# A change to a kernel

A Trainium2 kernel in raw Bass. Each change is traced through the code before it is run; then its result is given, and at the end why.

## The inputs

The reference program's inputs, by name, type and shape:

~~~text
x: float32 [2, 2048, 512]
ctx_1024: float32 [2, 77, 512]
L0_attn_Wz: float32 [4, 512, 128]
L0_attn_bz: float32 [4, 128]
L0_attn_Wh: float32 [4, 512, 128]
L0_attn_bh: float32 [4, 128]
L0_attn_Wg: float32 [512, 512]
L0_attn_bg: float32 [512]
L0_xattn_Wq: float32 [512, 512]
L0_xattn_bq: float32 [512]
L0_xattn_Wk: float32 [512, 512]
L0_xattn_bk: float32 [512]
L0_xattn_Wv: float32 [512, 512]
L0_xattn_bv: float32 [512]
L0_xattn_Wo: float32 [512, 512]
L0_xattn_bo: float32 [512]
L0_ffn_gate_W: float32 [512, 4]
L0_ffn_gate_b: float32 [4]
L0_ffn_W1: float32 [4, 512, 512]
L0_ffn_b1: float32 [4, 512]
L0_ffn_g1: float32 [4, 512]
L0_ffn_be1: float32 [4, 512]
L0_ffn_W2: float32 [4, 512, 512]
L0_ffn_b2: float32 [4, 512]
L0_ffn_g2: float32 [4, 512]
L0_ffn_be2: float32 [4, 512]
~~~

## The kernel

This version passes the check below. Parts that the changes do not touch are left out, as marked.

~~~python
from contextlib import ExitStack
import numpy as np
import concourse.bass as bass
from concourse import mybir
F32, F32R, I32 = mybir.dt.float32, mybir.dt.float32r, mybir.dt.int32
ACT = mybir.ActivationFunctionType
ALU = mybir.AluOpType
AX = mybir.AxisListType
P = 128
B, S, D = 2, 2048, 512
T = B * S
KC = D // P
CH = 512
TPC = CH // P
NCH = T // CH
NT = T // P
CPB = S // CH
NH, DH = 16, 32
HPG = P // DH
SK = 77
GK = HPG * SK
NE = 4
EPS = 1e-5
# ... lines 24 to 29 stand in the diff
PLANNED = max(EARLY, NSLOT - EARLY)
FRONT = 18
HI, LO = 0, 1
SQ = 32
ROUTE_CHOSEN, ROUTE_COUNTED, ROUTE_SHIFTED, ROUTE_WEIGHED, NROUTE = 7, 11, 13, 21, 28
TERMS = ((HI, HI), (HI, LO), (LO, HI))
ROW_BZ, ROW_BH, ROW_BG, ROW_BQ, ROW_BK, ROW_G1, ROW_BE1 = 0, 4, 8, 12, 16, 20, 36
NROWS = 52
TABW = NE * REG // P
def need(engine, semaphore, value):
    if isinstance(value, int) and value <= 0:
        return
    engine.wait_ge(semaphore, value)
def need_alone(engine, semaphore, value, passed):
    need(engine, semaphore, value)
    engine.sem_inc(passed, 1)
def decoder_layer(nc, io, out, scratch_kind="Internal"):
    ctx = ExitStack()
    with ctx:
        def sb(name, shape, dt):
            return ctx.enter_context(nc.sbuf_tensor(name, shape, dt))
        def sem(name):
            return ctx.enter_context(nc.semaphore(name))
        def sems(names):
            return [sem(n) for n in names.split()]
        def dram(name, shape, dt):
            return nc.dram_tensor(name, shape, dt, kind=scratch_kind).ap()
# ... lines 57 to 67 left out
        R = sb("operands", [P, 136 * KB_], F32R)
# ... lines 69 to 124 left out
        tile_slots = f_at(24, 2 * NSLOT).bitcast(I32).rearrange("p (i w) -> p i w", w=2)
# ... lines 126 to 130 left out
        before = sb("before", [P, P], F32)
# ... lines 132 to 157 left out
        counts = sb("counts", [P, TPC + 1, NE], F32)
        pos = sb("positions", [P, TPC, NE], F32)
        kval = sb("kth_value", [P, 2, 2, TPC], F32)
        slot_ix = [sb(f"slot_rows{i}", [P, 2, TPC], I32) for i in range(2)]
        payload = [sb(f"slot_payload{i}", [P, TPC, 2, 2], I32) for i in range(2)]
        base_scale = sb("base_scale", [P, TPC], F32)
        base_shift = sb("base_shift", [P, TPC], F32)
        plan_e = sb("plan_experts", [P, NSLOT + 3], I32)
        plan_row = sb("plan_rows", [P, NSLOT], I32)
        plan_around = sb("plan_arounds", [P, (NSLOT + 1) // 2], I32)
        warm = sb("table_warm", [P, 1], F32)[:, :]
        tile_no = sb("tile_numbers", [P, PLANNED], F32)
        tile_ge = sb("tile_behind", [P, NE - 1, PLANNED], F32)
        tile_e = sb("tile_experts", [P, PLANNED], F32)
        tile_row = sb("tile_rows", [P, PLANNED], F32)
        tile_int = sb("tile_ints", [P, PLANNED], I32)
        total = sb("expert_totals", [P, NE], F32)
        total_i = sb("expert_total_ints", [P, NE], I32)
        tiles = sb("expert_tiles", [P, NE], F32)
        taken = sb("expert_tiles_taken", [P, NE], F32)
        first = sb("expert_first_tile", [P, NE], F32)
        jump = sb("expert_row_jump", [P, NE], F32)
        gix = [sb(f"gather_rows{i}", [P, 1], I32) for i in range(2)]
        six = [sb(f"scatter_rows{i}", [P, 1], I32) for i in range(2)]
        c_st = sb("moe_stats", [P, 2, 6], F32)
        c_mv = sb("moe_mean_var", [P, 2, 2], F32)
# ... lines 184 to 189 stand in the diff
        st1 = sb("ln1_stats", [P, TPC, 6], F32)
        mv1 = sb("ln1_mean_var", [P, TPC, 2], F32)
        ve1 = sb("ln1_var_eps", [P, TPC], F32)
        rs1 = sb("ln1_rstd", [P, TPC], F32)
        st2 = sb("ln2_stats", [P, TPC, 6], F32)
        mv2 = sb("ln2_mean_var", [P, TPC, 2], F32)
        mean2 = sb("ln2_mean", [P, NT], F32)
        ve2 = sb("ln2_var_eps", [P, NT], F32)
        rs2 = sb("ln2_rstd", [P, NT], F32)
        ps = ctx.enter_context(nc.psum_tensor("banks", [P, 8, CH], F32))
        mm_bank = [ps[:, i, :] for i in (2, 3)]
        s_banks = ps[:, 4:8, 0:GK]
        t_bank = [ps[:, i, :] for i in (0, 1)]
        z_bank = [ps[:, i, :] for i in (2, 3)]
        h_bank = [ps[:, i, :] for i in (4, 5)]
        g_bank = [ps[:, i, :] for i in (6, 7)]
        k_bank = z_bank + g_bank[::-1]
        cx_bank, m1_bank, m2_bank = ([ps[:, i, :] for i in pair] for pair in ((4, 5), (6, 3), (1, 7)))
        ch_bank, wb_bank, tail_bank = (ps[:, i, :] for i in (2, 0, 7))
        (const_ready, prow_in, ptr_done, pcol_ready, ctx_in, wk_in, wv_in, wz_in, wh_in, wg_in,
         w_hi, w_lo, ctxT_done, ctxT_hi, ctxT_lo, k_done, k_hi, k_lo, v_done, v_ready,
         zero_out, v_out, kzero, k_placed, pool_step, dve_passed, pool_passed) = sems(
            "const_ready prow_in ptr_done pcol_ready ctx_in wk_in wv_in wz_in wh_in wg_in "
            "w_hi w_lo ctxT_done ctxT_hi ctxT_lo k_done k_hi k_lo v_done v_ready "
            "zero_out v_out kzero k_placed pool_step dve_passed pool_passed")
        (x_in, ln1_stat, ln1_aggr, ln1_eps, ln1_rstd, xn_ready, a_t_done, xnT_hi, a_t_read, z_done,
         h_done, z_ready, b_ready, a_ready, h_ready, carry_ready, hT_hi, hT_lo, g_done, gate_ready, gh_ready,
         x1_out, ln2_stat, ln2_aggr, ln2_eps, ln2_rstd, split_hi, split_lo, split_out) = sems(
            "x_in ln1_stat ln1_aggr ln1_eps ln1_rstd xn_ready a_t_done xnT_hi a_t_read z_done "
            "h_done z_ready b_ready a_ready h_ready carry_ready hT_hi hT_lo g_done gate_ready gh_ready "
            "x1_out ln2_stat ln2_aggr ln2_eps ln2_rstd split_hi split_lo split_out")
        (consts_done, gw_in, bo_in, x1_in, v_in, mask_ready, x1n_ready, x1b_ready, b_t_done, x1T_hi, features_read,
         mm_done, mm_read, qT_hi, s_done, s_read, shift_ready, p_rec, p_ready, pT_by_act, pT_by_dve, outT_hi,
         ln3_stat, ln3_aggr, ln3_eps, ln3_rstd, xf_ready, base_scaled, base_ready, route, route_exp,
         scattered, scattered_aside, prefill_ready, prefill_out) = sems(
            "consts_done gw_in bo_in x1_in v_in mask_ready x1n_ready x1b_ready b_t_done x1T_hi features_read "
            "mm_done mm_read qT_hi s_done s_read shift_ready p_rec p_ready pT_by_act pT_by_dve outT_hi "
            "ln3_stat ln3_aggr ln3_eps ln3_rstd xf_ready base_scaled base_ready route route_exp "
# ... lines 228 to 237 stand in the diff
        gix_ready, six_ready, xf_filled = sems("gix_ready six_ready xf_filled")
        late_in, late_hi, late_lo = sems("late_in late_hi late_lo")
        gathered = [sem(f"gathered{i}") for i in range(2)]
        added = [sem(f"added{i}") for i in range(2)]
        split_in = [sem(f"split_in{i}") for i in range(2)]
        xf_out = [sem(f"xf_out{i}") for i in range(TPC)]
        base_out = [sem(f"base_out{i}") for i in range(2)]
        def t_group(c):
            return 0 if isinstance(c, int) and c == 0 else 8 * c - 4
        def tg_group(c):
            return 8 * (NCH - 1) + 4 if isinstance(c, int) and c == NCH - 1 else 8 * c + 8
        A_T_GROUPS = 8 * NCH
        T_ORDER = "p00 p01 p02 p03 x0 x1 x2 x3 p10 p11 p12 p13 p20 p21 p22 p23 p30 p31 p32 p33".split()
        MM_ORDER = "o0 o1 o2 r o3 v0 q0 v1 q1 q2 v2 q3 g v3".split()
        T_FIRST = T_ORDER
        MM_FIRST = "v0 q0 v1 q1 q2 v2 q3 v3".split()
        T_LAST = "p00 p01 p02 p03 p10 p11 p12 p13 p20 p21 p22 p23 xf0 xf1 p30 p31 p32 p33 xf2 xf3".split()
        MM_LAST = "o0 o1 r v0 o2 v1 o3 v2 v3 g".split()
        LEAD = {id(T_ORDER): "x0 x1 x2 x3".split(), id(MM_ORDER): "q0 q1 q2 q3".split()}
        FIRST = {id(T_ORDER): T_FIRST, id(MM_ORDER): MM_FIRST}
        LAST = {id(T_ORDER): T_LAST, id(MM_ORDER): MM_LAST}
        TAIL = {id(T_ORDER): "xf0 xf1 xf2 xf3".split(), id(MM_ORDER): "o0 o1 o2 o3 r".split()}
        def groups_of(order, c):
            if isinstance(c, int) and not 1 <= c < NCH - 1:
                named = LEAD if c < 0 else FIRST if c == 0 else LAST if c == NCH - 1 else TAIL
                return [(g, i % 2) for i, g in enumerate(named[id(order)])]
# ... lines 264 to 312 left out
        def tiles_of(engine, tile):
# ... lines 314 to 322 left out
            for i in range(FRONT):
                tile(i // 2, i % 2, lambda: by_tile(i), NSLOT - 1 - i)
            engine.wait_ge(plan_ready, 2)
            with engine.Fori(FRONT // 2, (NSLOT - 5) // 2) as n:
                held = []
                for u in range(2):
                    tile(n, u, lambda: by_pair(n, held, u), NSLOT)
            for i in range(NSLOT - 5, NSLOT):
                if i % 2 == 0:
                    held = []
                tile(i // 2, i % 2, lambda: by_pair(i // 2, held, i % 2), NSLOT - 1 - i)
# ... lines 334 to 337 left out
        def _(sp):
# ... lines 339 to 355 left out
            for hl in range(HPG):
                rows = slice(hl * DH, (hl + 1) * DH)
# ... lines 358 to 374 left out
            def load_late(c, first):
                need(sp, late_lo, c)
                src = io["L0_xattn_Wo" if first else "L0_xattn_Wq"].rearrange("(k p) f -> k p f", p=P)
                k = c if first else c - KC
                sp.dma_start(w_late, src[k] if isinstance(c, int) else src[bass.ds(k, 1)].rearrange(
                    "k p f -> p (k f)")).then_inc(late_in, 16)
            def a_chunk(c, first):
                for n in range(4):
                    if n == 1:
                        load_late(c, first)
# ... lines 385 to 444 left out
            def store_base(c, j, rows=None):
                t = 4 * c + j
                need(sp, base_ready, t + 1)
                sp.dma_start(out_v[t] if isinstance(t, int) else out_v[bass.ds(t, 1)].rearrange("n p f -> p (n f)"),
                             base[:, j % 2] if rows is None else rows).then_inc(base_out[j % 2], 16)
# ... lines 450 to 501 left out
            def load_slot_pairs(first, end):
                for n in range(first, end):
# ... lines 504 to 555 left out
            with sp.Fori(EARLY // 2, NSLOT // 2) as n:
                for u in range(2):
                    load_slots(n, u)
            load_slots(NSLOT // 2, 0)
            sp.wait_ge(added[0], 16 * ((NSLOT + 1) // 2))
            sp.wait_ge(added[1], 16 * (NSLOT // 2))
        @block.tensor
        def _(pe):
            def product(dst, terms, n_k, stationary, moving, part=None):
                last = None
                for t, (a, b) in enumerate(terms):
                    for k in range(n_k):
                        if part is not None and t * n_k + k not in part:
# ... lines 569 to 625 left out
            def t_free(c, name):
                before_c, group = group_before(c, name)
                if group is None:
# ... lines 629 to 933 left out
            def hidden_in(i, u):
                pe.wait_ge(n1_ready, i + 1)
                need(pe, hl_ready, i)
                for k in range(KC):
                    last = nc.tensor.transpose(ch_bank[:, k * P:(k + 1) * P], n1[u][:, k * P:(k + 1) * P], ident[:, :])
                last.then_inc(ch_done, 1)
            def second_product(i, u, e, between=None):
                pe.wait_ge(experts_ready, 2 * e + 2)
                pe.wait_ge(m2_filled, i + 1)
                pe.wait_ge(hh_ready, i + 1)
                expert_product(m2_bank[u], e, 1, hTc, (0, 1))
                pe.wait_ge(hl_ready, i + 1)
                if between is not None:
                    hidden_in(*between)
                expert_product(m2_bank[u], e, 1, hTc, (2,)).then_inc(m2_done, 1)
# ... lines 949 to 951 left out
            def c_tile(n, u, coming, after):
                i = 2 * n + u
                early = i if isinstance(i, int) else FRONT
                if after >= 2:
                    hidden_in(i, u)
                if after >= 3:
                    rows_in(n + 1 + u, 1 - u)
                if early == 0:
# ... lines 960 to 962 left out
                if early == 1:
                    pe.wait_ge(tail_pos_read, 1)
                    prime(m2_bank[1])
                experts = coming()
                if after >= 2:
                    first_product(i + 2, u, experts[4])
                second_product(i, u, experts[2], (i + 1, 1 - u) if 1 <= after < 3 else None)
                if early == 0:
# ... lines 971 to 991 left out
        def _(act):
# ... lines 993 to 1015 left out
            for m in range(KC):
                act.wait_ge(k_done, m + 1)
                nc.scalar.activation(kT[:, HI, :, m, :], k_bank[m][:, 0:B * SK].rearrange("p (b s) -> p b s", b=B),
                                     ACT.Identity, bias=pcol[:, ROW_BK + m:ROW_BK + m + 1]).then_inc(k_hi, 1)
# ... lines 1020 to 1032 left out
            def late_part(w, a, c, first):
                k = c if first else c - KC
                return w[:, a, k, :] if isinstance(c, int) else w[:, a, bass.ds(k, 1), :].rearrange("p k f -> p (k f)")
            def late_weight_hi(c, first):
                act.wait_ge(late_in, 16 * (c + 1))
                hi_part(late_part(wo if first else wq, HI, c, first), w_late, 1.0 if first else Q_SCALE).then_inc(late_hi, 1)
            def a_chunk(c, early, first=False, last=False):
                for m in range(KC):
# ... lines 1041 to 1045 left out
                    nc.scalar.activation(za[:, m % 2, :], z_bank[m % 2], ACT.Sigmoid,
                                         bias=pcol[:, ROW_BZ + m:ROW_BZ + m + 1]).then_inc(z_ready, 1)
                    if first and m == 2:
                        act.wait_ge(zero_out, 32)
                    if last and m == 2:
                        late_weight_hi(c, early)
                    if m == (2 if first else 1) or m == 3:
                        split_piece_hi(c, m // 2 if m == 3 else 0)
                h_hi(c, KC - 1)
                for m in range(KC):
# ... lines 1056 to 1062 left out
                    nc.scalar.activation(gate[:, m % 2, :], g_bank[m % 2], ACT.Sigmoid,
                                         bias=pcol[:, ROW_BG + m:ROW_BG + m + 1]).then_inc(gate_ready, 1)
                    if m == 2 or (m == 3 and not last):
                        split_piece_hi(c, m)
                if not last:
                    late_weight_hi(c, early)
            a_chunk(0, True, first=True)
# ... lines 1070 to 1074 left out
            def q_hi(c, m):
                act.wait_ge(mm_done, mm_num(c - 1, f"q{m}") + 1)
                nc.scalar.activation(qT[:, HI, m, :], mb(c - 1, f"q{m}"), ACT.Identity,
                                     bias=pcol[:, ROW_BQ + m:ROW_BQ + m + 1]).then_inc(qT_hi, 1)
            def exp_scores(c, m, tiles):
# ... lines 1080 to 1087 left out
                for j in tiles:
                    for hl in range(HPG):
                        keys, at = slice(hl * SK, (hl + 1) * SK), slice(HPG * j + hl, HPG * j + hl + 1)
                        nc.scalar.activation(pb[m % 2][:, j, keys], s_banks[:, j, keys], ACT.Exp,
                                             bias=nmax[:, m % 2, at], scale=-1.0,
# ... lines 1093 to 1108 left out
            def base_row(c, j):
                act.wait_ge(base_scaled, 2 * c + j // 2 + 1)
                need(act, base_out[j % 2], 16 * (2 * c + j // 2))
                nc.scalar.activation(base[:, j % 2, :], slot3(c)[:, j, :], ACT.Identity, scale=base_scale[:, j:j + 1],
                                     bias=base_shift[:, j:j + 1]).then_inc(base_ready, 1)
            def base_in_place(c, j):
                act.wait_ge(base_scaled, 2 * c + j // 2 + 1)
                act.wait_ge(xf_ready, 4 * c + j + 1)
                nc.scalar.activation(slot3(c)[:, j, :], slot3(c)[:, j, :], ACT.Identity, scale=base_scale[:, j:j + 1],
                                     bias=base_shift[:, j:j + 1]).then_inc(base_ready, 1)
# ... lines 1119 to 1227 left out
            act.wait_ge(g_done, KC * NCH)
            hi_part(ident_r, ident[:, :]).then_inc(mask_ready, 1)
            hi_part(mask_r.rearrange("p (h s) -> p h s", h=HPG),
                    causal[:, :].unsqueeze(1).to_broadcast([P, HPG, SK])).then_inc(mask_ready, 1)
            q_hi(0, 0)
            nc.scalar.activation(warm, ident[:, 0:1], ACT.Exp)
            split_piece_hi(NCH - 1, 3)
            q_hi(0, 1)
            for j in range(TPC):
                exp_scores(0, 0, (j,))
            q_hi(0, 2)
            exp_scores(0, 1, (0,))
            q_hi(0, 3)
            exp_scores(0, 1, (1,))
            first_turn()
            b_turn(1, back2=False)
            with act.Fori(2, NCH - 1) as c:
                b_turn(c)
            def row_of(rows, e):
                return rows[:, bass.ds(e, 1), :].rearrange("p e f -> p (e f)")
            def rows_hi(i, u):
                act.wait_ge(cx_done, i + 1)
                need(act, m1_done, i)
                hi_part(xT[:, HI].rearrange("p k t -> p (k t)"), cx_bank[u]).then_inc(cx_hi, 1)
            def fill_first(i, u, e):
                need(act, n1_ready, i - 1)
                nc.scalar.activation(m1_bank[u], row_of(b1_rows, e), ACT.Copy).then_inc(m1_filled, 1)
# ... lines 1255 to 1267 stand in the diff
            def weighed_be2(n, u, e):
                act.wait_ge(slots_in[u], 16 * (n + 1))
                need(act, y2_ready, 2 * n + u)
                nc.scalar.activation(wb_bank, row_of(be2_rows, e), ACT.Copy,
                                     scale=tile_slots[:, bass.ds(2 * n + u, 1), 1].bitcast(F32)).then_inc(wb_ready, 1)
            def hidden_norm(i, u):
                act.wait_ge(nm_ready, i + 1)
                need(act, ch_done, i - 1)
                nc.scalar.activation(n1[u], m1_bank[u], ACT.Identity, scale=c_rs[:, 0:1],
                                     bias=c_nm[:, 0:1]).then_inc(n1_ready, 1)
            def c_tile(n, u, coming, after):
                i = 2 * n + u
                early = i if isinstance(i, int) else FRONT
                experts = coming()
                if after >= 2:
                    fill_first(i + 2, u, experts[4])
                if early < 2:
                    hidden(i, experts[2])
# ... lines 1286 to 1292 stand in the diff
                        act.wait_ge(xf_out[j], 16 * NCH)
                    act.dma_start(be2_rows, io["L0_ffn_be2"].rearrange("e f -> (e f)").partition_broadcast(P).rearrange(
                        "p (e f) -> p e f", e=NE)).then_inc(be2_in, 16)
                if early == 1:
                    route_weights(NCH - 1)
                    act.wait_ge(be2_in, 16)
                if early >= 1:
                    weighed_be2(*((n, 0) if u else (n - 1, 1)), experts[1])
                if after >= 1:
                    hidden_norm(i + 1, 1 - u)
                if after >= 3:
                    rows_hi(i + 3, 1 - u)
                if 1 <= early < 3:
                    base_in_place(NCH - 1, early + 1)
            last_turn(NCH - 1)
            route_weights(NCH - 2)
            act.wait_ge(b1_in, 16)
            act.wait_ge(plan_ready, 1)
            act.wait_ge(primed, 1)
            fill_first(0, 0, expert_at(act, 0))
            for j in range(2, TPC):
                base_in_place(NCH - 2, j)
            for j in range(2):
                base_in_place(NCH - 1, j)
            rows_hi(1, 1)
            act.wait_ge(primed, 2)
            fill_first(1, 1, expert_at(act, 1))
            hidden_norm(0, 0)
            rows_hi(2, 0)
# ... lines 1322 to 1327 stand in the diff
            def lo_part(dst, src, hi):
                return V.tensor_tensor(dst, src, hi.bitcast(F32), ALU.subtract)
            V.memset(zeros_r[:, :].bitcast(F32), 0.0)
            V.memset(carry[:, :, :], 0.0).then_inc(kzero, 1)
            dve.wait_ge(ptr_done, 1)
            after_q = ROW_BQ + KC
            V.tensor_copy(pcol[:, 0:ROW_BQ], g_bank[0][:, 0:ROW_BQ])
            V.tensor_scalar(pcol[:, ROW_BQ:after_q], g_bank[0][:, ROW_BQ:after_q], Q_SCALE, None, ALU.mult)
            V.tensor_copy(pcol[:, after_q:], g_bank[0][:, after_q:NROWS]).then_inc(pcol_ready, 1)
            for half_k in range(2):
                dve.wait_ge(ctxT_hi, half_k + 1)
                lo_part(ctxT[:, LO, 2 * half_k:2 * half_k + 2, :],
                        t_bank[half_k][:, 0:2 * B * SK].rearrange("p (k n) -> p k n", k=2),
                        ctxT[:, HI, 2 * half_k:2 * half_k + 2, :]).then_inc(ctxT_lo, 1)
            def w_low(n, w, raw):
                dve.wait_ge(w_hi, n)
                lo_part(w[:, LO], raw, w[:, HI]).then_inc(w_lo, 1)
            w_low(1, wk, raw_wk)
            def xr(c, j):
                return ring[:, c % 3, j] if isinstance(c, int) else ring[:, bass.ds(c % 3, 1), j].rearrange(
                    "p r f -> p (r f)")
            def ln1_stats(c):
                need(dve, xn_ready, 4 * c)
                need_alone(dve, x_in, 16 * (c + 1), dve_passed)
                for j in range(TPC):
                    V.bn_stats(st1[:, j, :], xr(c, j)).then_inc(ln1_stat, 1)
                need_alone(dve, ln1_stat, 4 * (c + 1), dve_passed)
# ... lines 1355 to 1358 left out
                V.tensor_scalar_add(ve1[:, :], mv1[:, :, 1], EPS).then_inc(ln1_eps, 1)
# ... lines 1360 to 1399 left out
            def ln2_means(c):
# ... lines 1401 to 1406 left out
                V.tensor_scalar_add(ve2[:, t], mv2[:, :, 1], EPS).then_inc(ln2_eps, 1)
# ... lines 1408 to 1426 left out
            def late_weight_lo(c, first):
                dve.wait_ge(late_hi, c + 1)
                k = c if first else c - KC
                hi, lo = ((wo if first else wq)[:, a, k, :] if isinstance(c, int) else
                          (wo if first else wq)[:, a, bass.ds(k, 1), :].rearrange("p k f -> p (k f)") for a in (HI, LO))
                V.scalar_tensor_tensor(lo, w_late, 1.0 if first else Q_SCALE, hi.bitcast(F32), ALU.mult,
                                       ALU.subtract).then_inc(late_lo, 1)
            def a_chunk(c, early, first=False, ahead=2):
                for m in range(KC):
                    if first and m == 1:
# ... lines 1437 to 1440 left out
                    if first and m == 1:
                        ln1_stats(1)
                    if m == (2 if first else 1):
                        split_piece_lo(c, 0)
                    if first and m == 2:
                        ln1_apply(1)
                    if m < 2 and not first:
                        x1_rows(c - 1, 2 * m)
                        x1_rows(c - 1, 2 * m + 1)
                    if m == 2 and not first:
                        ln2_means(c - 1)
                    if m == 2 and not ahead:
                        late_weight_lo(c, early)
# ... lines 1454 to 1466 left out
                for m in (2, 3):
                    if first and m == 2:
# ... lines 1469 to 1476 left out
                if ahead:
                    late_weight_lo(c, early)
# ... lines 1479 to 1498 left out
            for q in range(P // SQ):
                rows = slice(q * SQ, (q + 1) * SQ)
# ... lines 1501 to 1505 left out
            a_chunk(0, True, first=True)
# ... lines 1507 to 1516 left out
            def max_scores(c, m, i):
                n = 4 * c + m
                pair, heads = slice(2 * i, 2 * i + 2), slice(2 * HPG * i, 2 * HPG * (i + 1))
# ... lines 1520 to 1524 left out
            def invert_sums(c, m):
# ... lines 1526 to 1528 left out
                V.reciprocal(srec[:, m % 2, :], ssum[:, m % 2, :]).then_inc(p_rec, 1)
# ... lines 1530 to 1551 left out
            def ln3_pair(c, i):
# ... lines 1553 to 1557 left out
                V.tensor_scalar_add(ve3[:, 2 * i:2 * i + 2], mv3[:, 2 * i:2 * i + 2, 1], EPS).then_inc(ln3_eps, 1)
            def ln3_scales(c, i):
                dve.wait_ge(ln3_rstd, 2 * c + i + 1)
                pair = slice(2 * i, 2 * i + 2)
# ... lines 1562 to 1597 left out
            def choose(c, at, parts=range(2)):
                other = gs[:, :, :].unsqueeze(2).to_broadcast([P, TPC, NE, NE])
                own = gs[:, :, :].unsqueeze(3).to_broadcast([P, TPC, NE, NE])
                if 0 in parts:
                    if at is None:
# ... lines 1603 to 1632 left out
            def weigh(c, parts=range(3)):
# ... lines 1634 to 1637 left out
                if 1 in parts:
# ... lines 1639 to 1642 left out
                    step(V.reciprocal(grec[:, 1, :], grec[:, 0, :]))
# ... lines 1644 to 1651 left out
            def slots(c, at, name="r", aside=0, parts=range(3)):
                if 0 in parts:
                    if at is None:
# ... lines 1655 to 1686 left out
            def first_tiles(experts):
                for e in experts:
                    if e == 0:
                        plan_step(V.memset(first[:, 0:1], 0.0))
                    else:
                        plan_step(V.tensor_tensor(first[:, e:e + 1], first[:, e - 1:e], tiles[:, e - 1:e], ALU.add))
# ... lines 1693 to 1705 left out
            def plan_rows(count, e):
                number, rows = tile_no[:, 0:count], tile_row[:, 0:count]
                plan_step(V.tensor_scalar(tile_ge[:, e - 1, 0:count], number, first[:, e:e + 1], None, ALU.is_ge))
                plan_step(V.scalar_tensor_tensor(rows, tile_ge[:, e - 1, 0:count], jump[:, e - 1:e], rows,
                                                 ALU.mult, ALU.add))
            def plan_experts(at, count, part):
                experts, rows = tile_e[:, 0:count], tile_row[:, 0:count]
                if part == 0:
                    plan_step(V.tensor_tensor(experts, tile_ge[:, 0, 0:count], tile_ge[:, 1, 0:count], ALU.add))
                    plan_step(V.tensor_tensor(experts, experts, tile_ge[:, 2, 0:count], ALU.add))
                else:
                    plan_step(V.tensor_copy(plan_e[:, at:at + count], experts))
                    plan_step(V.tensor_copy(plan_row[:, at:at + count], rows))
            def plan_early(part):
# ... lines 1720 to 1731 left out
                if part == 3:
                    plan_step(V.tensor_scalar(taken[:, :], first[:, :], -1.0, float(EARLY), ALU.mult, ALU.add))
                    plan_step(V.tensor_scalar(taken[:, :], taken[:, :], 0.0, None, ALU.max))
                    plan_step(V.tensor_tensor(taken[:, :], taken[:, :], tiles[:, :], ALU.min))
            def plan_late(part):
                count = NSLOT - EARLY
# ... lines 1738 to 1752 left out
            def pack_plan(part):
                pairs = plan_around[:, 1:(NSLOT + 1) // 2]
                behind = NSLOT - 2
                if part == 0:
                    plan_step(V.memset(plan_e[:, NSLOT:], 0))
                    plan_step(V.tensor_copy(pairs, plan_e[:, 0:behind:2]))
                for k in ((1,), (2, 3), (4, 5))[part]:
                    plan_step(V.scalar_tensor_tensor(pairs, plan_e[:, k:behind + k:2], float(NE ** k), pairs,
# ... lines 1761 to 1945 left out
            ln2_means(NCH - 1)
            max_scores(0, 1, 0)
            invert_sums(0, 0)
            q_lo(0, 2)
            dve.wait_ge(gw_in, 16 * (2 + KC))
            first_turn()
            b_turn(1, back2=False)
            b_turn(2)
            with dve.Fori(3, EARLY_CH + 1) as c:
                b_turn(c)
            b_turn(EARLY_CH + 1, totals=True)
            b_turn(EARLY_CH + 2, planned=True)
            def row_of(rows, e):
                return rows[:, bass.ds(e, 1), :].rearrange("p e f -> p (e f)")
            def rows_lo(i, u):
                dve.wait_ge(cx_hi, i + 1)
                lo_part(xT[:, LO].rearrange("p k t -> p (k t)"), cx_bank[u],
                        xT[:, HI].rearrange("p k t -> p (k t)")).then_inc(cx_lo, 1)
            def statistics(i, which, src, ready, stat):
                need_alone(dve, ready, i + 1, dve_passed)
                V.bn_stats(c_st[:, which, :], src).then_inc(stat, 1)
            def moments(i, which, stat, aggr):
                need_alone(dve, stat, i + 1, dve_passed)
                V.bn_aggr(c_mv[:, which, :], c_st[:, which, :]).then_inc(aggr, 1)
            def add_eps(i, first, second):
                if first:
                    dve.wait_ge(c1_aggr, i + 2)
# ... lines 1973 to 1979 stand in the diff
                V.tensor_copy(gix[u][:, :], tile_slots[:, bass.ds(2 * n + u, 1), 0]).then_inc(gix_ready, 1)
            def norm_shift(i):
                dve.wait_ge(c_rstd, i + 1)
                V.scalar_tensor_tensor(c_nm[:, 0:1], c_mv[:, 0, 0:1], -1.0, c_rs[:, 0:1], ALU.mult,
                                       ALU.mult).then_inc(nm_ready, 1)
            def hidden_lo(i):
                dve.wait_ge(hh_ready, i + 1)
                lo_part(hTc[:, LO].rearrange("p k t -> p (k t)"), ch_bank,
                        hTc[:, HI].rearrange("p k t -> p (k t)")).then_inc(hl_ready, 1)
            def out_factor(n, u):
                i = 2 * n + u
                dve.wait_ge(c_rstd, i + 3 + (isinstance(i, int) and i >= NSLOT - 3))
                dve.wait_ge(slots_in[u], 16 * (n + 1))
                V.tensor_tensor(c_a[:, 0:1], c_rs[:, 1:2], tile_slots[:, bass.ds(i, 1), 1].bitcast(F32),
                                ALU.mult).then_inc(scale_ready, 1)
            def out_shift(n, u, e):
                V.scalar_tensor_tensor(v2, m2_bank[u], c_mv[:, 1, 0:1], row_of(g2_rows, e), ALU.subtract,
                                       ALU.mult).then_inc(v2_ready, 1)
            def out_rows(n, u):
                i = 2 * n + u
                need(dve, added[u], 16 * n)
                dve.wait_ge(scale_ready, i + 1)
                V.tensor_copy(six[u][:, :], tile_slots[:, bass.ds(i, 1), 0]).then_inc(six_ready, 1)
                dve.wait_ge(v2_ready, i + 1)
                dve.wait_ge(wb_ready, i + 1)
                V.scalar_tensor_tensor(y2[u], v2, c_a[:, 0:1], wb_bank, ALU.mult, ALU.add).then_inc(y2_ready, 1)
            def c_tile(n, u, coming, after):
# ... lines 2007 to 2014 stand in the diff
                    dve.wait_ge(g2_in, 16)
                if early >= 1:
                    statistics(i - 1, 1, m2_bank[1 - u], m2_done, c2_stat)
# ... lines 2018 to 2029 stand in the diff
                    out_factor(*last)
                route_between(early)
                hidden_lo(i)
                if early == 0:
                    dve.wait_ge(tail_gate_done, 1)
                    biased_scores(NCH - 1, tail_bank).then_inc(tail_gate_read, 1)
                    choose(NCH - 1, None)
                    count(NCH - 1)
                if early >= 1:
                    out_rows(*last)
                if after >= 2:
                    statistics(i + 2, 0, m1_bank[u], m1_done, c1_stat)
                    moments(i + 2, 0, c1_stat, c1_aggr)
                if after >= 3:
                    rows_lo(i + 3, 1 - u)
                route_behind(early)
            def route_between(tile):
                if tile == 1:
                    weigh(NCH - 1, (0,))
                if tile == 2:
                    weigh(NCH - 1, (2,))
                if tile == 3:
                    slots(NCH - 1, None, aside=1, parts=(1,))
                if 4 <= tile < 10:
                    plan_late(2 * (tile - 4))
                if 10 <= tile < 12:
# ... lines 2056 to 2074 left out
            x2_rows(last, tail, 2)
            ln3_scales(last, 0)
            for j in range(2):
                ln3_apply(last, tail, j)
            x2_rows(last, tail, 3)
            ln3_pair(last, 1)
            read_positions(tail)
            gather_rows(2, 0)
            ln3_scales(last, 1)
            for j in range(2, TPC):
                ln3_apply(last, tail, j)
            rows_lo(1, 1)
            statistics(0, 0, m1_bank[0], m1_done, c1_stat)
            moments(0, 0, c1_stat, c1_aggr)
            add_eps(-1, True, False)
            for j in range(2):
                xf_features(last, tail, j)
            norm_shift(0)
            for j in range(2, TPC):
                xf_features(last, tail, j)
            statistics(1, 0, m1_bank[1], m1_done, c1_stat)
            moments(1, 0, c1_stat, c1_aggr)
            slots(last - 1, tail)
            rows_lo(2, 0)
            plan_early(3)
            tiles_of(dve, c_tile)
            i = NSLOT - 1
# ... lines 2102 to 2115 stand in the diff
            G.memset(tie[:, :, :], 0.0)
            for e in range(NE):
                G.memset(region0[:, e:e + 1], float(e * REG))
            G.iota(tok_i[:, :], pattern=[[SQ, TPC]], base=0, channel_multiplier=1)
            G.iota(tile_int[:, :], pattern=[[1, PLANNED]], base=0, channel_multiplier=0)
            G.iota(tab0[:, :, 0], pattern=[[1, TABW]], base=0, channel_multiplier=TABW)
            G.memset(ident[:, :], 0.0).then_inc(pool_step, 1)
            pool.wait_ge(pool_step, 1)
            G.affine_select(out=ident[:, :], in_=ident[:, :], compare_op=ALU.not_equal, fill=1.0, base=0,
                            pattern=[[-1, P]], channel_multiplier=1).then_inc(const_ready, 1)
            G.memset(kblk[:, :, :, :, :].rearrange("p a b m g -> p (a b m g)").bitcast(F32), 0.0).then_inc(pool_step, 1)
            for e in range(1, NE):
                G.memset(tie[:, e, 0:e], 1.0)
            G.affine_select(out=causal[:, :], in_=causal[:, :], compare_op=ALU.is_ge, fill=MASKED, base=0,
                            pattern=[[-1, SK]], channel_multiplier=1)
            G.affine_select(out=before[:, :], in_=before[:, :], compare_op=ALU.is_gt, fill=0.0, base=0,
                            pattern=[[1, P]], channel_multiplier=-1).then_inc(consts_done, 1)
            def ln1_pow(c):
                pool.wait_ge(ln1_eps, c + 1)
                need(pool, xn_ready, 4 * c)
                G.tensor_tensor(rs1[:, :], ve1[:, :], half[:, 0:TPC], ALU.pow).then_inc(ln1_rstd, 1)
            def ln2_pow(c):
                t = bass.ds(4 * c, 4)
                pool.wait_ge(ln2_eps, c + 1)
                G.tensor_tensor(rs2[:, t], ve2[:, t], half[:, 0:TPC], ALU.pow).then_inc(ln2_rstd, 1)
            ln1_pow(0)
            pool.wait_ge(kzero, 1)
            pool.wait_ge(w_hi, 4)
            G.dma_start(xf_d[T:T + P, :], zeros_r[:, 0:D].bitcast(F32)).then_inc(zero_out, 16)
            G.dma_start(out[T:T + P, :], zeros_r[:, 0:D].bitcast(F32)).then_inc(zero_out, 16)
# ... lines 2146 to 2153 left out
            def add_bo(c, js):
                for j in js:
                    need_alone(pool, x1n_ready, 4 * c + j + 1, pool_passed)
                    G.tensor_tensor(slot3(c)[:, j, :], slot3(c)[:, j, :], bo_rows, ALU.add).then_inc(x1b_ready, 1)
            def normalise(c, m):
                pool.wait_ge(p_rec, 4 * c + m + 1)
                p3 = pb[m % 2].rearrange("p j (h s) -> p (j h) s", h=HPG)
                G.tensor_tensor(p3, p3, srec[:, m % 2, :].unsqueeze(2).to_broadcast([P, TPC * HPG, SK]),
                                ALU.mult).then_inc(p_ready, 1)
            def ln3_pow(c, i):
                pool.wait_ge(ln3_eps, 2 * c + i + 1)
                need(pool, xf_ready, 4 * (c - 1) + 2 * i + 2)
                pair = slice(2 * i, 2 * i + 2)
                G.tensor_tensor(rs3[:, pair], ve3[:, pair], half[:, 0:2], ALU.pow).then_inc(ln3_rstd, 1)
            def scatter(c, j, aside=0, ks=range(2)):
                need_alone(pool, route, NROUTE * (c + 1), pool_passed)
                for k in ks:
                    G.indirect_dma_start(slots_d, bass.IndirectOffsetOnAxis(slot_ix[aside][:, k, j:j + 1], 0),
# ... lines 2172 to 2212 left out
            def gather(n, u):
                i = 2 * n + u
                need(pool, cx_done, i - 1)
                need(pool, gathered[u], 16 * n)
                need_alone(pool, gix_ready, i + 1, pool_passed)
                G.indirect_dma_start(xg[u], None, xf_d, bass.IndirectOffsetOnAxis(gix[u][:, 0:1], 0)).then_inc(
                    gathered[u], 16)
            def widen_gate(wide, narrow):
                G.memset(wide[:, :, NE:SQ], 0.0)
                G.tensor_copy(wide[:, :, 0:NE], narrow[:, :, :]).then_inc(pool_step, 1)
            pool.wait_ge(prefill_out, 16)
            pool.wait_ge(gw_in, 16 * (2 + KC))
            pool.wait_ge(g_done, KC * NCH)
            widen_gate(wide_gate_p, gate_wp)
            b_turn(0, back=False, back3=False)
            b_turn(1, back3=False)
            b_turn(2, back3=False)
            with pool.Fori(3, NCH - 1) as c:
                b_turn(c)
            for j in range(TPC):
                pool.wait_ge(xf_out[j], 16 * EARLY_CH)
            last_turn(NCH - 1)
            def add_out(n, u):
                i = 2 * n + u
                need(pool, added[1 - u], 16 * (n + u))
                need(pool, y2_ready, i + 1)
                need_alone(pool, six_ready, i + 1, pool_passed)
# ... lines 2240 to 2246 stand in the diff
                G.tensor_tensor(c_rs[:, which], c_ve[:, which], half[:, which], ALU.pow).then_inc(c_rstd, 1)
            def c_tile(n, u, coming, after):
                i = 2 * n + u
# ... lines 2250 to 2260 stand in the diff
                    scatter(last - 1, early // 2, ks=(early % 2,))
                elif early < 16:
                    scatter(last, (early - 8) // 2, aside=1, ks=(early % 2,))
                if early >= 1:
                    add_out(*((n, 0) if u else (n - 1, 1)))
            last = NCH - 1
            gather(1, 0)
            for j in range(2):
                scatter(last - 2, j, aside=1)
            ln3_pow(last, 0)
            for j in range(2, TPC):
                scatter(last - 2, j, aside=1)
            gather(1, 1)
            ln3_pow(last, 1)
            rstd(-1, True, False)
            for i in range(2):
# ... lines 2277 to 2283 stand in the diff
    from concourse.bass_utils import run_bass_kernel_spmd
    nc = bacc.Bacc("TRN2", target_bir_lowering=False, num_devices=1)
    arrays = {f"in_{name}": np.ascontiguousarray(array) for name, array in inputs.items()}
    io = {name: nc.dram_tensor(f"in_{name}", arrays[f"in_{name}"].shape, mybir.dt.from_np(arrays[f"in_{name}"].dtype),
                               kind="ExternalInput").ap() for name in inputs}
    out = nc.dram_tensor("out", [T + P, D], F32, kind="ExternalOutput").ap()
    decoder_layer(nc, io, out)
    result = run_bass_kernel_spmd(nc, [arrays], core_ids=[0]).results[0]["out"]
    return result[:T].reshape(B, S, D)
~~~

## The check

Each version is built for the chip and then run in the instruction-level simulator with its race detector on. The run must end, and the outputs must be finite and agree with the reference within bounds. A version can fail by a data race, a semaphore race, a deadlock, NaN or inf, wrong values, a read of memory that it has not written, or a refusal by the build. The simulator fills memory that was never written with NaN and refuses most reads of bytes that still belong to an earlier tile.

## Change 1, to the kernel above

~~~diff
--- before.py
+++ after.py
@@ -24,6 +24,7 @@
 MASKED = 2.0 ** 99
 Q_SCALE = -float(DH) ** -0.5
 NSLOT = 2 * T // P + NE - 1
+ROOTS_FROM = 2
 REG = (T // P + NE + 2) * P
 EARLY_CH = NCH - 4
 EARLY = 2 * EARLY_CH * TPC - (NE - 1)
@@ -184,6 +185,7 @@
         c_ve = sb("moe_var_eps", [P, 2], F32)
         c_rs = sb("moe_rstd", [P, 2], F32)
         c_nm = sb("moe_shift", [P, 1], F32)
+        eps = sb("eps", [P, 1], F32)
         c_a = sb("moe_scale", [P, 1], F32)
         pcol = sb("param_cols", [P, NROWS], F32)
         carry = sb("carry", [P, KC, NCH + B + 1], F32)
@@ -228,10 +230,10 @@
             "scattered scattered_aside prefill_ready prefill_out")
         xf_back, xf_turned = sems("xf_back xf_turned")
         (b1_in, b2_in, g2_in, be2_in, tail_gate_done, tail_gate_read, tail_pos_done, tail_pos_read, plan, plan_ready, experts_ready, cx_done, cx_hi, cx_lo, primed, m1_filled, m1_done,
-         ch_done, relu_done, hh_ready, hl_ready, m2_filled, m2_done, c1_stat, c1_aggr, c2_stat, c2_aggr, c_eps, c_rstd,
+         ch_done, relu_done, hh_ready, hl_ready, m2_filled, m2_done, c1_stat, c1_aggr, c2_stat, c2_aggr, c_dev, c_rstd,
          nm_ready, n1_ready, scale_ready, v2_ready, wb_ready, y2_ready) = sems(
             "b1_in b2_in g2_in be2_in tail_gate_done tail_gate_read tail_pos_done tail_pos_read plan plan_ready experts_ready cx_done cx_hi cx_lo primed m1_filled m1_done "
-            "ch_done relu_done hh_ready hl_ready m2_filled m2_done c1_stat c1_aggr c2_stat c2_aggr c_eps c_rstd "
+            "ch_done relu_done hh_ready hl_ready m2_filled m2_done c1_stat c1_aggr c2_stat c2_aggr c_dev c_rstd "
             "nm_ready n1_ready scale_ready v2_ready wb_ready y2_ready")
         w_in = [sem(f"w_in{i}") for i in range(2 * NE)]
         slots_in = [sem(f"slots_in{i}") for i in range(2)]
@@ -1255,13 +1257,25 @@
             def fill_second(i, u, e):
                 need(act, v2_ready, i - 1)
                 nc.scalar.activation(m2_bank[u], row_of(b2_rows, e), ACT.Copy).then_inc(m2_filled, 1)
-            def hidden(i, e):
+            def deviations(i, first, second):
+                if first:
+                    act.wait_ge(c1_aggr, i + 2)
+                if second:
+                    act.wait_ge(c2_aggr, i)
+                act.wait_ge(c_rstd, i + 1)
+                which = slice(0 if first else 1, 2 if second else 1)
+                nc.scalar.activation(c_ve[:, which], c_mv[:, which, 1], ACT.Sqrt, bias=eps[:, 0:1]).then_inc(c_dev, 1)
+            def hidden(i, e, after=None):
+                if after == 1:
+                    deviations(i, True, False)
                 act.wait_ge(ch_done, i + 1)
                 for k in range(KC):
                     at = slice(k * P, (k + 1) * P)
                     nc.scalar.activation(ch_bank[:, at], ch_bank[:, at], ACT.Relu,
                                          scale=pcol[:, bass.ds(e * KC + (ROW_G1 + k), 1)],
                                          bias=pcol[:, bass.ds(e * KC + (ROW_BE1 + k), 1)]).then_inc(relu_done, 1)
+                if after is not None:
+                    deviations(i + (after < 2), after >= 2, True)
                 need(act, m2_done, i)
                 act.wait_ge(relu_done, KC * (i + 1))
                 hi_part(hTc[:, HI].rearrange("p k t -> p (k t)"), ch_bank).then_inc(hh_ready, 1)
@@ -1286,7 +1300,7 @@
                     act.wait_ge(primed, 3 + early)
                 fill_second(i, u, experts[2])
                 if early >= 2:
-                    hidden(i, experts[2])
+                    hidden(i, experts[2], after)
                 if early == 0:
                     act.wait_ge(b_t_done, t_num(NCH, "xf3") + 1)
                     for j in range(TPC):
@@ -1322,6 +1336,7 @@
             act.wait_ge(b2_in, 16)
             tiles_of(act, c_tile)
             weighed_be2((NSLOT - 1) // 2, (NSLOT - 1) % 2, expert_at(act, NSLOT - 1))
+            deviations(NSLOT + 1, False, True)
         @block.vector
         def _(dve):
             V = nc.vector
@@ -1973,7 +1988,13 @@
                 if second:
                     dve.wait_ge(c2_aggr, i)
                 which = slice(0 if first else 1, 2 if second else 1)
-                V.tensor_scalar_add(c_ve[:, which], c_mv[:, which, 1], EPS).then_inc(c_eps, 1)
+                V.tensor_scalar_add(c_ve[:, which], c_mv[:, which, 1], EPS).then_inc(c_dev, 1)
+            def inverse(i, first, second):
+                dve.wait_ge(c_dev, i + 2)
+                if first:
+                    need(dve, n1_ready, i + 1)
+                which = slice(0 if first else 1, 2 if second else 1)
+                V.reciprocal(c_rs[:, which], c_ve[:, which]).then_inc(c_rstd, 1)
             def gather_rows(n, u):
                 need(dve, gathered[u], 16 * n)
                 dve.wait_ge(slots_in[u], 16 * (n + 1))
@@ -2007,8 +2028,6 @@
                 i = 2 * n + u
                 last = (n, 0) if u else (n - 1, 1)
                 early = i if isinstance(i, int) else FRONT
-                if after == 1:
-                    add_eps(i, True, False)
                 if early == 1:
                     dve.wait_ge(tail_pos_done, 1)
                     shifted_positions(tail_bank, True).then_inc(tail_pos_read, 1)
@@ -2018,12 +2037,16 @@
                     expert = coming()[1]
                     moments(i - 1, 1, c2_stat, c2_aggr)
                 if after == 1:
+                    inverse(i, True, False)
                     norm_shift(i + 1)
-                add_eps(i, after >= 2, early >= 1)
+                if early < ROOTS_FROM:
+                    add_eps(i, after >= 2, early >= 1)
                 if after >= 5:
                     gather_rows(n + 2 + u, 1 - u)
                 if early >= 1:
                     out_shift(*last, expert)
+                if early >= ROOTS_FROM:
+                    inverse(i + (after < 2), after >= 2, True)
                 if after >= 2:
                     norm_shift(i + 1)
                 if early >= 1:
@@ -2102,14 +2125,15 @@
             expert = expert_at(dve, i)
             statistics(i, 1, m2_bank[i % 2], m2_done, c2_stat)
             moments(i, 1, c2_stat, c2_aggr)
-            add_eps(i + 1, False, True)
             out_shift(i // 2, i % 2, expert)
+            inverse(NSLOT + 1, False, True)
             out_factor(i // 2, i % 2)
             out_rows(i // 2, i % 2)
         @block.gpsimd
         def _(pool):
             G = nc.gpsimd
             G.memset(half[:, :], -0.5)
+            G.memset(eps[:, :], EPS)
             G.memset(causal[:, :], 0.0)
             G.memset(before[:, :], 1.0)
             G.memset(ones[:, :], 1.0)
@@ -2240,7 +2264,7 @@
                 G.indirect_dma_start(out, bass.IndirectOffsetOnAxis(six[u][:, 0:1], 0), y2[u], None,
                                      compute_op=ALU.add).then_inc(added[u], 16)
             def rstd(i, first, second):
-                pool.wait_ge(c_eps, i + 2)
+                pool.wait_ge(c_dev, i + 2)
                 if first:
                     need(pool, n1_ready, i + 1)
                 which = slice(0 if first else 1, 2 if second else 1)
@@ -2250,11 +2274,8 @@
                 early = i if isinstance(i, int) else FRONT
                 if early == 0:
                     gather(2, 0)
-                if after == 1:
-                    rstd(i, True, False)
-                    rstd(i + 1, False, True)
-                else:
-                    rstd(i + (after < 1), after >= 2, early >= 1)
+                if early < ROOTS_FROM:
+                    rstd(i, True, early >= 1)
                 if after >= 5:
                     gather(n + 2 + u, 1 - u)
                 if early < 8:
@@ -2277,7 +2298,6 @@
                 pool.wait_ge(base_out[i], 16 * EARLY_CH * TPC // 2)
             pool.wait_ge(zero_out, 32)
             tiles_of(pool, c_tile)
-            rstd(NSLOT + 1, False, True)
             add_out((NSLOT - 1) // 2, (NSLOT - 1) % 2)
 def kernel(**inputs):
     import concourse.bacc as bacc
~~~

### Trace

1. The hunks, in order.
 - Constant `ROOTS_FROM = 2`.
 - New SBUF tile `eps` [P,1] F32.
 - Semaphore `c_eps` is renamed `c_dev`.
 - ACT gains `deviations` (reads `c_mv[:, which, 1]` and `eps`, writes `c_ve`, waits on `c1_aggr`, `c2_aggr` and `c_rstd`, increments `c_dev`). `hidden` gains `after`.
 - ACT `c_tile` passes `after` from tile 2 on. ACT adds a trailing `deviations(NSLOT + 1, False, True)`.
 - DVE `add_eps` increments `c_dev`. DVE gains `inverse` (reads `c_ve`, writes `c_rs`, increments `c_rstd`).
 - DVE `c_tile` loses `add_eps` at `after == 1`, keeps it only for tiles 0 and 1, and calls `inverse` from tile 2.
 - The DVE tail replaces `add_eps(i + 1, False, True)` with `inverse(NSLOT + 1, False, True)`.
 - Pool memsets `eps`, and `rstd` waits on `c_dev`. Pool `c_tile` calls `rstd` for tiles 0 and 1 only, and the trailing `rstd` is gone.

2. Constants. T=4096, NT=32, so NSLOT = 64+4-1 = 67. `tiles_of` runs tiles 0..17 with after = 66-i, then `Fori(9, 31)` for tiles 18..61 with after=67, then tiles 62..66 with after=4,3,2,1,0.

3. Operands. ACT Sqrt takes fp32 SBUF input and a [P,1] SBUF bias. `V.reciprocal` is a VectorE operation on SBUF. `c_ve` is [P,2], and `which` cuts one or two columns. The new tile holds 4 bytes per partition. These are legal.

4. Who writes `eps` before the first ACT read? `G.memset(eps[:, :], EPS)` is near the top of the Pool stream. The first `deviations` is at tile 2 and waits `c_rstd` >= 3, which Pool's `rstd(1, True, True)` raises long after the memset. Pool starts work in program order on each core, and each core writes its own partitions of both instructions, so completion of `rstd` on all eight cores follows the memset. This closes.

5. Handover of `c_dev` at the start.
 - `add_eps(-1, True, False)` gives c_dev=1. Pool `rstd(-1)` waits 1 and gives c_rstd=1.
 - Tile 0: `add_eps(0, True, False)` gives 2, `rstd(0)` waits 2, c_rstd=2.
 - Tile 1: `add_eps(1, True, True)` gives 3, `rstd(1)` waits 3, c_rstd=3.
 - Tile 2, ACT: `deviations(2, True, True)` waits c_rstd >= 3, then gives c_dev=4. DVE `inverse(2)` waits 4 and gives c_rstd=4.
 Two engines increment `c_dev`, but ACT's first increment stands behind c_rstd=3, which stands behind c_dev=3. No mixed wait results.

6. Does tile 2 make progress? ACT waits c1_aggr >= 4. The DVE supplies it at the end of tile 1 through `moments(i + 2, 0, ...)` with i=1. ACT waits c2_aggr >= 2. DVE tile 2 supplies it in `moments(i - 1, 1, c2_stat, c2_aggr)` before it reaches `inverse`. That needs m2_done >= 2, the product of tile 1, whose `hidden(1)` was already done. The relu needs ch_done >= 3, from n1 of tile 2, written by `hidden_norm(2)` in ACT tile 1 after `norm_shift(2)`. The tile runs.

7. A middle trip, tile i=30. `deviations(30, True, True)` waits c1_aggr >= 32, c2_aggr >= 30, c_rstd >= 31, and gives c_dev=32. `inverse(30, ...)` waits c_dev >= 32 and n1_ready >= 31, and gives c_rstd=32. `norm_shift(31)` waits 32. `moments(29, 1)` has given c2_aggr=30. All match.

8. Is `c_mv` or `c_rs` overwritten while another engine reads it? `moments(i + 2, 0)` comes after `norm_shift(i + 1)`, which waits the `c_rstd` of `inverse(i)`, itself behind ACT's read through `c_dev`. `c_rs[:, 0]` is read by ACT in `hidden_norm(i)`, and `inverse` waits n1_ready >= i+1. `c_rs[:, 1]` is read by `out_factor` on the DVE, and its `scale_ready` is waited in `out_rows` before the next tile. From tile 2 on, `c_ve` is rewritten only after `act.wait_ge(c_rstd, i + 1)`. These close.

9. The last trips have a shifted argument: `deviations(i + (after < 2), after >= 2, True)`. The argument feeds both `act.wait_ge(c2_aggr, i)` and `act.wait_ge(c_rstd, i + 1)`. Is the shift right for both?
 - Tile 64, after=2: `deviations(64, True, True)` waits c2_aggr >= 64, c_rstd >= 65, and gives c_dev=66. `moments(63, 1)` gives c2_aggr=64. Good.
 - Tile 65, after=1: `deviations(65, True, False)` waits c1_aggr >= 67 and c_rstd >= 66, and gives c_dev=67. `moments(66, 0)` ran in DVE tile 64, so c1_aggr=67. Good. `inverse(65, True, False)` waits 67 and gives c_rstd=67.
 - After the relu, `deviations(66, False, True)` waits c2_aggr >= 66 and c_rstd >= 67. The second is met, the first needs a producer.

10. Who raises `c2_aggr` to 66? Tile j on the DVE runs `moments(j - 1, 1, ...)` once, so it reaches 65 in tile 65. The 66th increment is `moments(65, 1)` in DVE tile 66, behind `statistics(65, 1, ...)`, which waits m2_done >= 66. That increment comes from `second_product(65, ...)`, which has `pe.wait_ge(hh_ready, i + 1)` with 66. The 66th `hh_ready` is the `hi_part(hTc...)` of `hidden(65)`, on ACT directly behind the blocked `deviations(66, False, True)`. ScalarE's queue is strict FIFO, so it cannot pass.

11. Could the DVE reach tile 66 another way? In tile 65 it calls `inverse(66, False, True)`, waiting c_dev >= 68, which only that blocked ACT instruction would supply. DVE, PE and ACT therefore all wait in a ring. The former code waited c2_aggr >= i = 65 here, through `add_eps(i, after >= 2, early >= 1)`; only Pool's `rstd(i + 1, False, True)` carried the shifted index.

12. The tail confirms the index error independently. `deviations(NSLOT + 1, False, True)` waits c2_aggr >= 68, while which=1 moments run once for each of the 67 tiles, 67 in all. The replaced `add_eps(i + 1, False, True)` waited 67. Even without tile 65, this wait could never be met.

13. Weighing. The start and steady loop are sound by steps 4 to 8. At tile 65 the wait for c2_aggr >= 66 depends on work behind itself, on every schedule, and the tail wait for 68 exceeds the total. No earlier race or bad value appears in the printed lines. The forecast is a deadlock in the last tiles.

Verdict before the run: it deadlocks (chance of passing: 3 in 100).

### Result

The version failed with a data race.

~~~text
RaceCondition: Single-core race (core 0)
READ(moe_mean_var) without proper synchronization with prior op WRITE(moe_mean_var) which is DVE instruction #1292, but this READ is only synchronized with DVE instructions through #1291.
Prior Instruction I-15732 : DVE BNStatsAggregate out=[dt.float32@moe_mean_var_set+2:[[4, 128], [1, 2]]] in=[dt.float32@moe_stats_set+6:[[12, 128], [1, 6]]]  update:S[c2_aggr]++1
Current Instruction I-15736 : DVE TensorScalarPtr out=[dt.float32@rows_set+10240:[[16384, 128], [1, 512]]] in=[dt.float32@banks_set+3584:[[4096, 128], [1, 512]], dt.float32@moe_mean_var_set+2:[[4, 128], [1, 1]], dt.float32@rows_set:R[DVE_tmp_15743][[16384, 128], [1, 512]]] op0=AluOpType.subtract reverse0=False op1=AluOpType.mult reverse1=False apply_transpose=False is_tensor_scalar_addr=False is_scalar_tensor_tensor=True is_tensor_tensor_scan=False negate_second_output=False  update:S[v2_ready]++1
~~~

## Trying a fix

The message's WRITE is `moments`, DVE #1292, filling `c_mv[:, 1]` and raising `c2_aggr`. The READ is `out_shift`, which takes `c_mv[:, 1, 0:1]` and is synchronized only through #1291. Its PSUM operand at 3584 is bank 7, `m2_bank[1]`, so an odd tile; tile 1, read in tile 2, fits. Confining `add_eps` to tiles below `ROOTS_FROM` removed the DVE's `c2_aggr` wait before `out_shift`; `inverse` follows too late. For tile i, `out_shift` needs count i+1. Waiting inside it also covers the tail, where `add_eps` was replaced. Steps 10 and 12 found a second fault: second-only `deviations` calls ask for 66, 67 and 68 where `moments` has given 65, 66 and 67. Subtracting one there leaves the needed `c_rstd` indices alone.

~~~diff
--- before.py
+++ after.py
@@ -1262,5 +1262,5 @@
                     act.wait_ge(c1_aggr, i + 2)
                 if second:
-                    act.wait_ge(c2_aggr, i)
+                    act.wait_ge(c2_aggr, i if first else i - 1)
                 act.wait_ge(c_rstd, i + 1)
                 which = slice(0 if first else 1, 2 if second else 1)
@@ -2015,4 +2015,5 @@
                                 ALU.mult).then_inc(scale_ready, 1)
             def out_shift(n, u, e):
+                dve.wait_ge(c2_aggr, 2 * n + u + 1)
                 V.scalar_tensor_tensor(v2, m2_bank[u], c_mv[:, 1, 0:1], row_of(g2_rows, e), ALU.subtract,
                                        ALU.mult).then_inc(v2_ready, 1)
~~~

Each `out_shift` now follows the completed `moments` of its tile; the tail asks for 67, which 67 tiles supply. `c_dev` reaches 66 in tile 64, 68 in tile 65, 69 in tile 66 and 70 at the tail, matching `inverse` and `out_factor`. The second-only waits no longer depend on work behind them. No tile or semaphore is added. The remaining risk is another race hidden by the early stop, or a left-out line; passing is likely. Chance of passing: 88 in 100.

The patched version passed the check.

The patched version passed, which confirms the two edits together; neither was run alone, nor on a chip. The patch cures both faults and keeps the square roots on ScalarE. In `out_shift` it restores the threshold `add_eps` used to carry; in tile 1, where `add_eps` still waits for the same count, the new wait is redundant. No part of the change is given up.

## Why change 1 failed

The Trainium skill's VectorE page decides: program order does not make a same-engine read-after-write safe. Before the change, `dve.wait_ge(c2_aggr, i)` in `add_eps` protected the read.

A chip would likely be harmed too. That page measured a fresh `[P,1]` `tensor_reduce` statistic read stale by the next op; one intervening DVE op cures it. At `after` 4, 3, 2 and 0 and in the tail nothing intervenes. That measurement used `tensor_reduce`, so for `bn_aggr` the harm is inferred.

The trace in hindsight. Step 8 was too narrow. It asked who overwrites `c_mv` and `c_rs`, closed with "These close", and never asked whether the DVE's own read in `out_shift` waits for `moments`. Step 11 even quoted the old `add_eps` wait, but used it only for its index. The printed order `moments`, `gather_rows`, `out_shift`, `inverse`, with no `c2_aggr` wait left on the DVE from tile 2 on, shows the race at tile 2, long before tile 65. Step 13's "No earlier race" is false, and so is its claim that the steady loop is sound by steps 4 to 8.

The second fault in steps 9 to 12 recounts correctly, though the failing run stopped on the race and never showed it. In the patched version `i if first else i - 1` lowers the `c2_aggr` thresholds to 65 in tile 65, 66 in tile 66 and 67 in the tail, while `c_rstd` is still awaited at 67, 68 and 69.

To carry over. When an operation that carried a wait is removed or moves to another engine, list every later instruction on the old engine that relied on that wait, including reads of the same engine's own output. On the DVE, program order alone does not cover such reads.
